# A change to a kernel

A Trainium2 kernel in Tile. Each change is traced through the code before it is run; then its result is given, and at the end why.

## The inputs

The reference program's inputs, by name, type and shape:

~~~text
L0_attn_x: float32 [16, 256, 128]
L0_attn_Wq: float32 [128, 128]
L0_attn_bq: float32 [128]
L0_attn_Wl: float32 [128, 32]
L0_attn_bl: float32 [32]
L0_attn_Wk: float32 [32, 128]
L0_attn_bk: float32 [128]
L0_attn_Wv: float32 [32, 128]
L0_attn_bv: float32 [128]
L0_attn_Wo: float32 [128, 128]
L0_attn_bo: float32 [128]
L0_ffn_Wqkv: float32 [6, 128, 3072]
L0_ffn_q_scale: float32 [6, 64]
L0_ffn_k_scale: float32 [6, 64]
L0_ffn_Wo: float32 [6, 1024, 128]
L0_ffn_ln_g: float32 [6, 128]
L0_ffn_ln_b: float32 [6, 128]
L0_ffn_W1: float32 [6, 128, 682]
L0_ffn_b1: float32 [6, 682]
L0_ffn_W2: float32 [6, 341, 128]
L0_ffn_b2: float32 [6, 128]
L1_attn_in_proj_w: float32 [644, 128]
L1_attn_conv_w: float32 [384, 4]
L1_attn_conv_b: float32 [384]
L1_attn_init_states: float32 [4, 64, 64]
L1_attn_dt_bias: float32 [4]
L1_attn_A_log: float32 [4]
L1_attn_D: float32 [4]
L1_attn_norm_w: float32 [256]
L1_attn_out_proj_w: float32 [128, 256]
L1_ffn_wqkv: float32 [2, 128, 1536]
L1_ffn_q_scale: float32 [2, 64]
L1_ffn_k_scale: float32 [2, 64]
L1_ffn_wo: float32 [2, 512, 128]
L1_ffn_ln_g: float32 [2, 128]
L1_ffn_ln_b: float32 [2, 128]
L1_ffn_w1: float32 [2, 128, 682]
L1_ffn_b1: float32 [2, 682]
L1_ffn_w2: float32 [2, 341, 128]
L1_ffn_b2: float32 [2, 128]
~~~

## The kernel

This version passes the check below. Parts that the changes do not touch are left out, as marked.

~~~python
from contextlib import ExitStack, contextmanager
import numpy as np
import concourse.bass as bass
import concourse.tile as tile
from concourse import mybir
from concourse._compat import with_exitstack
from concourse.masks import make_identity
F32 = mybir.dt.float32
BF16 = mybir.dt.bfloat16
I32 = mybir.dt.int32
AF = mybir.ActivationFunctionType
ALU = mybir.AluOpType
AX = mybir.AxisListType
P = 128
B = 16
S = 256
T = B * S
NBLK = T // P
TT = 512
NTT = T // TT
E = 64
HID = 341
CHUNKS = [(0, 128), (128, 128), (256, 85)]
HIDDEN = -1.0e30
EPS = 1e-5
class Stack:
    def __init__(self, ctx, tc):
        self.tc, self.nc = tc, tc.nc
        nc = tc.nc
        self.const = ctx.enter_context(tc.tile_pool(name="const", bufs=1))
        self.pools, self.wides = None, None
        self.small = ctx.enter_context(tc.tile_pool(name="small", bufs=4))
        self.norm = ctx.enter_context(tc.tile_pool(name="norm", bufs=2))
        self.n = 0
        c = self.const
        self.ident = c.tile([P, P], F32, name="ident")
        make_identity(nc, self.ident)
        self.mean_w = c.tile([P, P], F32, name="mean_w")
        nc.gpsimd.memset(self.mean_w, 1.0 / P)
        self.neg_half = c.tile([P, 32], F32, name="neg_half")
        nc.gpsimd.memset(self.neg_half, -0.5)
        self.tiny = c.tile([P, 32], F32, name="tiny")
        nc.gpsimd.memset(self.tiny, 1e-24)
        self.ident_bf = c.tile([P, P], BF16, name="ident_bf")
        nc.vector.tensor_copy(self.ident_bf, self.ident)
        self.center = c.tile([P, P], F32, name="center")
# ... lines 47 to 50 left out
    def banks(self):
        with ExitStack() as stack:
            pool = lambda kind: stack.enter_context(
                self.tc.tile_pool(name=f"ps_{kind}", bufs=2, space=bass.MemoryType.PSUM)
            )
            self.pools = {kind: pool(kind) for kind in ("mm", "s", "t", "o")}
            yield
            self.pools = None
    @contextmanager
    def pairs(self):
        with self.tc.tile_pool(name="ps_wide", bufs=1, space=bass.MemoryType.PSUM) as pool:
            self.wides = pool
            yield
            self.wides = None
    @contextmanager
    def resident_x(self, load):
        with self.tc.tile_pool(name="x", bufs=1) as pool:
            self.x = pool.tile([P, T], F32, name="x")
            if load:
                for t in range(NTT):
                    self.nc.sync.dma_start(self.x[:, bass.ts(t, TT)], self.xd[:, bass.ts(t, TT)])
            yield
            for t in range(NTT):
                self.nc.sync.dma_start(self.xd[:, bass.ts(t, TT)], self.x[:, bass.ts(t, TT)])
            self.x = None
    def wide(self, kind, what):
        return self.wides.tile([P, 1024], F32, tag=f"wide_{kind}", name=self.name(what))
    def ps(self, kind):
        if self.wides is not None:
            return self.wide(kind if kind in ("t", "o") else "t", kind)[:, 0:512]
        return self.pools[kind].tile([P, 512], F32, tag=kind, name=self.name(kind))
    def add_shifted(self, what, b, t0, n):
        for rows, off in ((slice(0, 64), 0), (slice(64, P), 1)):
            c0 = self.pad + t0 + off
            ys = self.y[rows, b, c0 : c0 + n]
            self.nc.vector.tensor_add(ys, ys, what[rows])
    def name(self, what):
        self.n += 1
        return f"{what}_{self.n}"
    def evac(self, out, in_):
        self.n += 1
        if self.n % 2:
            self.nc.vector.tensor_copy(out, in_)
        else:
            self.nc.scalar.copy(out, in_)
    def rsqrt(self, out, in_):
        self.nc.gpsimd.tensor_tensor(out, in_, self.neg_half[:, : in_.shape[1]], ALU.pow)
    def token_rsqrt_of_mean(self, squares, weight, eps):
        nc = self.nc
        n = squares[0].shape[1] // P
        ps = self.ps("o")
        for b in range(n):
            for i, sq in enumerate(squares):
                nc.tensor.matmul(
                    ps[:, b : b + 1],
                    sq[:, b * P : (b + 1) * P],
                    weight,
                    start=(i == 0),
                    stop=(i == len(squares) - 1),
                )
        var = self.small.tile([P, 4], F32, tag="var", name=self.name("var"))
        nc.vector.tensor_scalar_add(var[:, :n], ps[:, :n], eps)
        rstd = self.small.tile([P, 4], F32, tag="rstd", name=self.name("rstd"))
        self.rsqrt(rstd[:, :n], var[:, :n])
        pb = self.ps("mm")
        for b in range(n):
            nc.tensor.transpose(
                pb[:, b * P : (b + 1) * P], rstd[:, b : b + 1].to_broadcast([P, P]), self.ident
            )
        return pb
    def layernorm(self, out, h):
        nc = self.nc
        pm = self.ps("mm")
        nc.tensor.matmul(pm, self.mean_w, h, start=True, stop=True)
        cen = self.norm.tile([P, TT], F32, tag="cen", name=self.name("cen"))
        nc.vector.tensor_sub(cen, h, pm)
        sq = self.norm.tile([P, TT], F32, tag="sqn", name=self.name("sqn"))
        nc.gpsimd.tensor_mul(sq, cen, cen)
        pb = self.token_rsqrt_of_mean([sq], self.mean_w[:, 0:1], EPS)
        nc.vector.tensor_mul(out, cen, pb)
    def normed(self, out):
        for t in range(NTT):
            sl = bass.ts(t, TT)
            self.layernorm(out[:, sl], self.x[:, sl])
def load_x(k, x):
    nc = k.nc
    with k.tc.tile_pool(name="xload", bufs=1) as pool:
        xt = pool.tile([P, NBLK, P], F32, name="xt")
        src = x.rearrange("b s d -> (b s) d").rearrange("(c p) d -> p c d", p=P)
        for q in range(NTT):
            nc.sync.dma_start(xt[:, 4 * q : 4 * q + 4, :], src[:, 4 * q : 4 * q + 4, :])
        for q in range(NTT):
            pt = k.ps("t")
            for j in range(4):
                nc.tensor.transpose(pt[:, j * P : (j + 1) * P], xt[:, 4 * q + j, :], k.ident)
            k.evac(k.x[:, q * TT : (q + 1) * TT], pt)
@with_exitstack
def latent_attention(ctx: ExitStack, k: Stack, w):
    nc = k.nc
    H, D, LAT = 16, 8, 32
    SCALE = D**-0.5
    wp = ctx.enter_context(k.tc.tile_pool(name="la_w", bufs=1))
    work = ctx.enter_context(k.tc.tile_pool(name="la", bufs=2))
    deep = ctx.enter_context(k.tc.tile_pool(name="la_deep", bufs=3))
    wq = wp.tile([P, 4, 4, 32], F32, name="wq")
    wk = wp.tile([LAT, 4, 4, 32], F32, name="wk")
    bq = wp.tile([P, 4], F32, name="bq")
    bk = wp.tile([P, 4], F32, name="bk")
    for t in (wq, wk, bq, bk):
        nc.gpsimd.memset(t, 0.0)
    wl = wp.tile([P, LAT], F32, name="wl")
    wv = wp.tile([LAT, P], F32, name="wv")
    wo = wp.tile([P, P], F32, name="wo")
    bl = wp.tile([LAT, 1], F32, name="bl")
    bo = wp.tile([P, 1], F32, name="bo")
    bv = wp.tile([P, P], F32, name="bv")
    nc.sync.dma_start(wl, w["Wl"])
    nc.sync.dma_start(bl, w["bl"].unsqueeze(1))
    for g in range(4):
        cols = slice(32 * g, 32 * g + 32)
        nc.sync.dma_start(wq[:, g, :, 0:D], w["Wq"][:, cols].rearrange("p (r d) -> p r d", d=D))
        nc.sync.dma_start(wk[:, g, :, 0:D], w["Wk"][:, cols].rearrange("p (r d) -> p r d", d=D))
    for r in range(4):
        for bt, name in ((bq, "bq"), (bk, "bk")):
            nc.sync.dma_start(
                bt[32 * r : 32 * r + D, :],
                w[name].rearrange("(g r d) -> r d g", r=4, d=D)[r],
            )
    nc.sync.dma_start(wv, w["Wv"])
    nc.sync.dma_start(bv, w["bv"].partition_broadcast(P))
    nc.sync.dma_start(wo, w["Wo"])
    nc.sync.dma_start(bo, w["bo"].unsqueeze(1))
    xn = wp.tile([P, T], F32, name="xn")
    k.normed(xn)
    for t in range(NTT):
        sl = bass.ts(t, TT)
        pl = k.ps("mm")
        nc.tensor.matmul(pl[0:LAT, :], wl, xn[:, sl], start=True, stop=True)
        lat = work.tile([LAT, TT], F32, tag="lat", name=k.name("lat"))
        nc.scalar.activation(lat, pl[0:LAT, :], AF.Identity, bias=bl)
        qT = work.tile([P, 4, TT], F32, tag="qT", bufs=3, name=k.name("qT"))
        kT = work.tile([P, 4, TT], F32, tag="kT", name=k.name("kT"))
        for g in range(4):
            pq = k.ps("mm")
            nc.tensor.matmul(
                pq, wq[:, g].rearrange("p r d -> p (r d)"), xn[:, sl], start=True, stop=True
            )
            nc.vector.tensor_scalar(qT[:, g, :], pq, bq[:, g : g + 1], SCALE, ALU.add, ALU.mult)
            pk = k.ps("mm")
            nc.tensor.matmul(
                pk, wk[:, g].rearrange("p r d -> p (r d)"), lat, start=True, stop=True
            )
            nc.scalar.activation(kT[:, g, :], pk, AF.Identity, bias=bk[:, g : g + 1])
        v = work.tile([P, 4, P], F32, tag="v", name=k.name("v"))
        pv = k.ps("mm")
        for c in range(4):
            nc.tensor.matmul(
                pv[:, c * P : (c + 1) * P], lat[:, c * P : (c + 1) * P], wv, start=True, stop=True
            )
        nc.vector.tensor_add(
            v, pv.rearrange("p (c d) -> p c d", d=P), bv.unsqueeze(1).to_broadcast([P, 4, P])
        )
        oT = work.tile([P, TT], F32, tag="oT", name=k.name("oT"))
        pot = k.ps("mm")
        for c in range(4):
            s0 = (c // 2) * S
            po = k.ps("o")
            sums = k.small.tile([P, H], F32, tag="sums", name=k.name("sums"))
            for r in range(4):
                rows = slice(32 * r, 32 * r + D)
                for gp in range(2):
                    heads = [8 * gp + r, 8 * gp + 4 + r]
                    pss = k.ps("s").rearrange("p (h j) -> p h j", h=2)
                    for i in range(2):
                        nc.tensor.matmul(
                            pss[:, i, :],
                            qT[rows, 2 * gp + i, c * P : (c + 1) * P],
                            kT[rows, 2 * gp + i, s0 : s0 + S],
                            start=True,
                            stop=True,
                        )
                    nmax = k.small.tile([P, 2], F32, tag="nmax", name=k.name("nmax"))
                    nc.vector.tensor_reduce(nmax, pss, AX.X, ALU.max, negate=True)
                    pr = deep.tile([P, 2, S], F32, tag="pr", name=k.name("pr"))
                    for i, h in enumerate(heads):
                        nc.scalar.activation(
                            pr[:, i, :],
                            pss[:, i, :],
                            AF.Exp,
                            bias=nmax[:, i : i + 1],
                            accum_out=sums[:, h : h + 1],
                        )
                    pt = k.ps("t").rearrange("p (h j i) -> p h j i", h=2, j=2)
                    for i in range(2):
                        for j in range(2):
                            nc.tensor.transpose(
                                pt[:, i, j, :], pr[:, i, j * P : (j + 1) * P], k.ident
                            )
                    prT = deep.tile([P, 2, 2, P], F32, tag="prT", name=k.name("prT"))
                    k.evac(prT, pt)
                    for i, h in enumerate(heads):
                        for j in range(2):
                            nc.tensor.matmul(
                                po[:, h * D : (h + 1) * D],
                                prT[:, i, j, :],
                                v[:, (c // 2) * 2 + j, h * D : (h + 1) * D],
                                start=(j == 0),
                                stop=(j == 1),
                            )
            rs = k.small.tile([P, H], F32, tag="rs", name=k.name("rs"))
            nc.vector.reciprocal(rs, sums)
            o = work.tile([P, H, D], F32, tag="o", name=k.name("o"))
            nc.vector.tensor_mul(
                o,
                po[:, 0:P].rearrange("p (h d) -> p h d", d=D),
                rs.unsqueeze(2).to_broadcast([P, H, D]),
            )
            nc.tensor.transpose(
                pot[:, c * P : (c + 1) * P], o.rearrange("p h d -> p (h d)"), k.ident
            )
        k.evac(oT, pot)
        px = k.ps("mm")
        nc.tensor.matmul(px, wo, oT, start=True, stop=True)
        nc.vector.scalar_tensor_tensor(k.x[:, sl], px, bo, k.x[:, sl], ALU.add, ALU.add)
def window_mask(nc, once, W):
    raw = once.tile([P, 2, 2 * W], F32, name="mask_f32")
    nc.gpsimd.memset(raw, 0.0)
    for c in range(P // W):
        rows = raw[c * W : (c + 1) * W]
        for base, mult, step in ((0, -1, 1), (W, 1, -1)):
            nc.gpsimd.affine_select(
                out=rows,
                in_=rows,
                compare_op=ALU.is_ge,
                fill=HIDDEN,
                base=base,
                pattern=[[0, 2], [step, 2 * W]],
                channel_multiplier=mult,
            )
    nc.gpsimd.memset(raw[0:W, 0, 0:W], HIDDEN)
    mask = once.tile([P, 2, 2 * W], BF16, name="mask")
    nc.vector.tensor_copy(mask, raw)
    return mask
def rsqrt_of(k, n2, n):
    nc = k.nc
    x = k.small.tile([P, 32], F32, tag="rx", name=k.name("rx"))[:, 0:n]
    y = k.small.tile([P, 32], F32, tag="ry", name=k.name("ry"))[:, 0:n]
    t = k.small.tile([P, 32], F32, tag="rt", name=k.name("rt"))[:, 0:n]
    nc.vector.tensor_max(x, n2, k.tiny[:, 0:n])
    nc.vector.tensor_scalar(y.bitcast(I32), x.bitcast(I32), 1, None, ALU.logical_shift_right)
    nc.vector.tensor_scalar(
        y.bitcast(I32), y.bitcast(I32), -1.0, float(0x5F3759DF), ALU.mult, ALU.add
    )
    for _ in range(3):
        nc.gpsimd.tensor_mul(t, y, y)
        nc.gpsimd.tensor_mul(t, t, x)
        nc.gpsimd.tensor_scalar(t, t, -0.5, 1.5, ALU.mult, ALU.add)
        nc.gpsimd.tensor_mul(y, y, t)
    return y
class Attention:
    def __init__(self, k, pools, H, W, wqkv, wo, tab, mask, values):
        self.k, self.H, self.W = k, H, W
        self.work, self.deep = pools
        self.wqkv, self.wo, self.tab, self.mask = wqkv, wo, tab, mask
        self.NP = H // 2
        self.KS = 2 * W
        self.NC = P // W
        self.vt, self.vc = values
        self.rots, self.kT, self.qT, self.v, self.pr, self.prT, self.o, self.oT = (
            {} for _ in range(8)
        )
    def run(self):
        stages = (
            (0, self.scores),
            (2, self.project),
            (2, self.values),
            (0, self.weights),
            (1, self.transposes),
            (0, self.apply),
            (0, self.output),
        )
        for i in range(-2, NBLK):
            for ahead, stage in stages:
                if 0 <= i + ahead < NBLK:
                    stage(i + ahead)
    def project(self, n):
        k, nc, H, NP = self.k, self.k.nc, self.H, self.NP
        b, blk = divmod(n, 2)
        HE = H * E
        half = E // 2
        c0 = self.W + blk * P
        lhs = k.y[:, b, c0 : c0 + P]
        n2 = k.small.tile([P, 2, H], F32, tag="n2", name=k.name("n2"))
        rots = []
        for which in range(2):
            pq = k.wide("q", "pq")
            for c in range(HE // 512):
                col = which * HE + c * 512
                nc.tensor.matmul(
                    pq[:, c * 512 : (c + 1) * 512],
                    lhs,
                    self.wqkv[:, col : col + 512],
                    start=True,
                    stop=True,
                )
            pq = pq[:, 0:HE]
            sq = self.deep.tile([P, H, E], F32, tag="sq", name=k.name("sq"))
            nc.scalar.activation(sq.rearrange("p h e -> p (h e)"), pq, AF.Square)
            rot = self.work.tile([P, H, E], F32, tag=f"rot{which}", name=k.name("rot"))
            t2 = self.deep.tile([P, H, 2, half], F32, tag="t2", name=k.name("t2"))
            cos = self.tab[:, 2 * which, blk, :].unsqueeze(1)
            sin = self.tab[:, 2 * which + 1, blk, :].rearrange("p (i e) -> p i e", i=2)
            nc.vector.tensor_mul(
# ... lines 364 to 381 left out
    def transposes(self, n):
        k, nc, NP = self.k, self.k.nc, self.NP
        b, blk = divmod(n, 2)
        if blk == 0:
            self.kT[b] = self.work.tile([P, NP, S], F32, tag="kT", name=k.name("kT"))
        kT = self.kT[b]
        qT = self.qT[n] = self.work.tile([P, NP, P], F32, tag="qT", name=k.name("qT"))
        rots = self.rots.pop(n)
        for rot, dst in ((rots[0], qT), (rots[1], kT[:, :, blk * P : (blk + 1) * P])):
# ... lines 391 to 395 left out
    def values(self, n):
        k, nc, H, W = self.k, self.k.nc, self.H, self.W
        b, blk = divmod(n, 2)
        HE = H * E
        t0 = W + blk * P
        vt, vc = self.vt[n % 3], self.vc[n % 3]
        pv = k.wide("o", "pv")
        wv = self.wqkv[:, 2 * HE : 3 * HE]
# ... lines 404 to 407 left out
        G = wv.shape[1]
# ... lines 409 to 430 left out
    def scores(self, n):
        k, nc, W, NP, KS = self.k, self.k.nc, self.W, self.NP, self.KS
        b, blk = divmod(n, 2)
        qT, kT = self.qT.pop(n), self.kT[b]
        ps = k.wide("s", "s")
# ... lines 436 to 458 left out
        nm = k.small.tile([P, 2, NP], F32, tag="nm", name=k.name("nm"))
        nc.vector.tensor_reduce(nm, sc, AX.X, ALU.max, negate=True)
        pr = self.pr[n] = self.deep.tile([P, NP, 2, KS], F32, tag="pr", name=k.name("pr"))
# ... lines 462 to 466 left out
        pr = pr.rearrange("p c i j -> p (c i j)")
        nc.scalar.activation(pr, pr, AF.Exp)
    def weights(self, n):
        k, nc = self.k, self.k.nc
        pr = self.pr.pop(n).rearrange("p c i j -> p (c i j)")
        pt = k.wide("t", "pt").rearrange("p (g i) -> p g i", i=P)
        for g in range(8):
            nc.tensor.transpose(pt[:, g, :], pr[:, g * P : (g + 1) * P], k.ident)
        prT = self.prT[n] = self.deep.tile([P, 8, P], F32, tag="prT", name=k.name("prT"))
        nc.scalar.copy(prT, pt)
    def apply(self, n):
        k, nc, W, NP = self.k, self.k.nc, self.W, self.NP
        prT, v = self.prT.pop(n), self.v.pop(n)
        o = self.o[n] = self.deep.tile([P, NP, 2, E], F32, tag="o", name=k.name("o"))
        for c0 in range(0, NP, 4):
            po = k.wide("o", "po").rearrange("p (i n) -> p i n", i=2)[:, :, 0 : 4 * (E + 1)]
            po = po.rearrange("p i (c e) -> p i c e", e=E + 1)
            for c in range(4):
                for ch in range(self.NC):
                    for par in range(2):
                        if W == 64:
                            rows, g = slice(0, P), 2 * (c0 + c) + par
                        else:
                            rows, g = slice(64 * par, 64 * par + 64), c0 + c
                        nc.tensor.matmul(
                            po[ch * W : (ch + 1) * W, par, c, :],
                            prT[rows, g, ch * W : (ch + 1) * W],
                            v[rows, ch, g, :],
                            start=True,
                            stop=True,
                        )
            rs = k.small.tile([P, 2, 4], F32, tag="rs", name=k.name("rs"))
            nc.vector.reciprocal(rs, po[:, :, :, E])
            nc.vector.tensor_mul(
                o[:, c0 : c0 + 4].rearrange("p c i e -> p i c e"),
                po[:, :, :, 0:E],
                rs.unsqueeze(3).to_broadcast([P, 2, 4, E]),
            )
    def output(self, n):
        k, nc, NP = self.k, self.k.nc, self.NP
        b, blk = divmod(n, 2)
        if blk == 0:
            self.oT[b] = self.work.tile([P, NP, S], F32, tag="oT", bufs=1, name=k.name("oT"))
        oT, o = self.oT[b], self.o.pop(n)
        pt = k.wide("t", "pt")[:, 0 : NP * P].rearrange("p (c t) -> p c t", t=P)
# ... lines 512 to 516 left out
        py = k.wide("o", "py")[:, 0:S]
# ... lines 518 to 522 left out
def ffn_norm(k, deep, t):
    nc = k.nc
    h = k.y[:, 2 * t : 2 * t + 2, k.pad : k.pad + S]
    ps = k.wide("ts"[t % 2], "pm")
    pm, pv = ps[:, 0:TT], ps[:, TT : TT + 4]
    nc.tensor.matmul(pm.rearrange("p (n s) -> p n s", s=S), k.center, h, start=True, stop=True)
    sq = k.norm.tile([P, TT], F32, tag="sqn", name=k.name("sqn"))
    nc.scalar.activation(sq, pm, AF.Square)
    cen = k.norm.tile([P, TT], F32, tag="cen", name=k.name("cen"))
# ... lines 532 to 536 left out
    var = k.small.tile([P, 4], F32, tag="var", name=k.name("var"))
    nc.vector.tensor_scalar_add(var, pv, EPS)
    rstd = k.small.tile([P, 4], F32, tag="rstd", name=k.name("rstd"))
# ... lines 540 to 545 left out
    xn = deep.tile([P, TT], F32, tag="xn", name=k.name("xn"))
    nc.vector.tensor_mul(xn, cen, pb)
    return xn
def feed_forward(k, pools, w1, w2, b1, b2, t, xn):
    nc = k.nc
    work, deep = pools
    ga = work.tile([P, 3, TT], F32, tag="ga", bufs=1, name=k.name("ga"))
    for c, (c0, n) in enumerate(CHUNKS):
# ... lines 554 to 558 left out
        gl = deep.tile([P, TT], F32, tag="gl", name=k.name("gl"))
# ... lines 560 to 563 left out
    py = k.wide("o", "py")[:, 0:TT]
    for c, (_, n) in enumerate(CHUNKS):
        nc.tensor.matmul(py, w2[0:n, c, :], ga[0:n, c, :], start=(c == 0), stop=(c == 2))
    for rows, off in ((slice(0, 64), 0), (slice(64, P), 1)):
        c0 = k.pad + off
# ... lines 569 to 573 left out
def local_transformer(ctx: ExitStack, k: Stack, w, H, W, rope, depth, out=None):
    nc = k.nc
    NP = H // 2
    once = ctx.enter_context(k.tc.tile_pool(name=f"lt{W}_once", bufs=1))
    wp = ctx.enter_context(k.tc.tile_pool(name=f"lt{W}_w", bufs=2))
    work = ctx.enter_context(k.tc.tile_pool(name=f"lt{W}_work", bufs=2))
    deep = ctx.enter_context(k.tc.tile_pool(name=f"lt{W}_deep", bufs=2))
    pools = (work, deep)
    k.pad = W
    k.y = once.tile([P, B, W + S + 1], F32, name="y")
    nc.gpsimd.memset(k.y[:, :, 0 : W + 1], 0.0)
    mask = window_mask(nc, once, W)
    rt = once.tile([P, 4, 2, E], F32, name="rt")
    for i in range(4):
        nc.sync.dma_start(rt[:, i], rope[i].rearrange("(c p) e -> p c e", p=P))
    cols = {}
    for name in ("ln_g", "ln_b", "b2"):
        cols[name] = once.tile([P, depth], F32, name=f"c_{name}")
        nc.sync.dma_start(cols[name], w[name].rearrange("l p -> p l"))
    b1 = once.tile([P, depth, 6], F32, name="b1")
    for i in range(6):
        c0, n = CHUNKS[i % 3]
# ... lines 596 to 598 left out
    vt = [once.tile([P, groups, 8, E + 1], F32, name=f"vt{i}") for i in range(3)]
    vc = [once.tile([P, P // W, 8, E + 1], F32, name=f"vc{i}") for i in range(3)]
# ... lines 601 to 603 left out
    for t in range(NTT):
        xn = deep.tile([P, TT], F32, tag="xn", name=k.name("xn"))
        xt = deep.tile([P, TT], F32, tag="xt", name=k.name("xt"))
        nc.sync.dma_start(xt, k.xd[:, bass.ts(t, TT)])
        k.layernorm(xn, xt)
        for rows, off in ((slice(0, 64), 0), (slice(64, P), 1)):
# ... lines 610 to 613 left out
    for l in range(depth):
        wqkv = wp.tile([P, 3 * H * E], F32, tag="wqkv", bufs=1, name=k.name("wqkv"))
# ... lines 616 to 618 left out
        sc = wp.tile([P, 4, E], F32, tag="sc", name=k.name("sc"))
# ... lines 620 to 625 left out
        wo = wp.tile([P, NP, P], F32, tag="wo", bufs=1, name=k.name("wo"))
        nc.sync.dma_start(wo, w["wo"][l].rearrange("(c p) d -> p c d", p=P))
        w1 = wp.tile([P, 2 * HID], F32, tag="w1", name=k.name("w1"))
        nc.sync.dma_start(w1, w["w1"][l])
        w2 = wp.tile([P, 3, P], F32, tag="w2", name=k.name("w2"))
        for c, (c0, n) in enumerate(CHUNKS):
            nc.sync.dma_start(w2[0:n, c, :], w["w2"][l, c0 : c0 + n, :])
        nc.vector.tensor_scalar_mul(sc[:, 0:2], sc[:, 0:2], 8.0)
        tab = wp.tile([P, 4, 2, E], F32, tag="tab", name=k.name("tab"))
        nc.vector.tensor_mul(tab, rt, sc.unsqueeze(2).to_broadcast([P, 4, 2, E]))
        pb = k.wide("o", "pb")[:, 0:6]
        bl = wp.tile([P, 6], F32, tag="bl", name=k.name("bl"))
# ... lines 638 to 656 left out
    for t in range(NTT):
        xt = deep.tile([P, TT], F32, tag="xt", name=k.name("xt"))
        nc.sync.dma_start(xt, k.xd[:, bass.ts(t, TT)])
        for rows, off in ((slice(0, 64), 0), (slice(64, P), 1)):
# ... lines 661 to 665 left out
        pt = k.wide("t", "pt")[:, 0:TT]
        for j in range(4):
            nc.tensor.transpose(pt[:, j * P : (j + 1) * P], xt[:, j * P : (j + 1) * P], k.ident)
        ot = deep.tile([P, 4, P], F32, tag="xn", name=k.name("ot"))
        k.evac(ot.rearrange("p c d -> p (c d)"), pt)
        dst = out.rearrange("b s d -> (b s) d").rearrange("(c p) d -> p c d", p=P)
        nc.sync.dma_start(dst[:, 4 * t : 4 * t + 4, :], ot)
@with_exitstack
def mamba(ctx: ExitStack, k: Stack, w):
    nc = k.nc
    H, DI, NC = 4, 256, 3
    TAPS = 4
    once = ctx.enter_context(k.tc.tile_pool(name="mb_once", bufs=1))
    work = ctx.enter_context(k.tc.tile_pool(name="mb_work", bufs=2))
    deep = ctx.enter_context(k.tc.tile_pool(name="mb_deep", bufs=3))
    tri = once.tile([P, 3, P], F32, name="tri")
# ... lines 682 to 693 left out
    gt = once.tile([P, P], F32, name="gt")
# ... lines 695 to 698 left out
    mean_w = once.tile([P, 1], F32, name="mb_mean_w")
# ... lines 700 to 702 left out
    win = once.tile([P, n_full + 1, P], F32, name="win")
# ... lines 704 to 707 left out
    wout = once.tile([P, DI], F32, name="wout")
    nc.sync.dma_start(wout, w["out_proj_w"])
    cw = once.tile([P, NC, TAPS], F32, name="cw")
    nc.sync.dma_start(cw, w["conv_w"].rearrange("(c p) k -> p c k", p=P))
    cb = once.tile([P, NC], F32, name="cb")
    nc.sync.dma_start(cb, w["conv_b"].rearrange("(c p) -> p c", p=P))
    nw = once.tile([P, 2], F32, name="nw")
    nc.sync.dma_start(nw, w["norm_w"].rearrange("(c p) -> p c", p=P))
    dcol = once.tile([P, 2], F32, name="dcol")
    init = once.tile([P, 2, P], F32, name="init")
    nc.gpsimd.memset(init, 0.0)
    for h in range(H):
        rows = slice(64 * (h % 2), 64 * (h % 2) + 64)
        nc.sync.dma_start(dcol[rows, h // 2 : h // 2 + 1], w["D"][h : h + 1].partition_broadcast(64))
        nc.sync.dma_start(init[rows, h // 2, rows], w["init_states"][h])
    dt_bias = once.tile([P, H], F32, name="dt_bias")
    nc.sync.dma_start(dt_bias, w["dt_bias"].partition_broadcast(P))
    a_neg = once.tile([P, H], F32, name="a_neg")
# ... lines 726 to 728 left out
    winT = once.tile([P, n_in], F32, name="winT")
    for c in range(n_full + 1):
        n = P if c < n_full else H
        pt = k.ps("t")
        nc.tensor.transpose(pt[:, 0:n], win[0:n, c, :], k.ident[0:n, 0:n])
        k.evac(winT[:, c * P : c * P + n], pt[:, 0:n])
    woutT = once.tile([P, 2, P], F32, name="woutT")
    initT = once.tile([P, 2, P], F32, name="initT")
    for src, dst in ((wout.rearrange("p (c d) -> p c d", d=P), woutT), (init, initT)):
        pt = k.ps("t")
# ... lines 739 to 741 left out
    xn = once.tile([P, T], F32, name="xn")
    k.normed(xn)
    sz = once.tile([P, 2, T], F32, name="sz")
    xc = once.tile([P, 2, T], F32, name="xc")
    bT = once.tile([E, T], F32, name="bT")
    cT = once.tile([P, T], F32, name="cT")
    dt = once.tile([P, NBLK, H], F32, name="dt")
    for t in range(NTT):
        sl = bass.ts(t, TT)
        for c in range(2):
            pz = k.ps("mm")
            nc.tensor.matmul(pz, winT[:, c * P : (c + 1) * P], xn[:, sl], start=True, stop=True)
            nc.scalar.activation(sz[:, c, sl], pz, AF.Silu)
        for c in range(NC):
# ... lines 756 to 759 left out
            acc = deep.tile([P, 2, S], F32, tag="acc", name=k.name("acc"))
# ... lines 761 to 791 left out
    u, z, z2, s = (once.tile([P, n], F32, name=f"sp_{i}") for i in "uzqs")
# ... lines 793 to 805 left out
    a = once.tile([P, NBLK, H], F32, name="a")
    nc.vector.tensor_mul(a, dt, a_neg.unsqueeze(1).to_broadcast([P, NBLK, H]))
    for b in range(B):
        sl = slice(b * S, (b + 1) * S)
# ... lines 810 to 813 left out
        cbm = work.tile([P, 3 * P], F32, tag="cbm", name=k.name("cbm"))
        nc.vector.tensor_mul(cbm, tri, pc[:, 0 : 3 * P])
        xdt = work.tile([P, 2, H, E], F32, tag="xdt", name=k.name("xdt"))
        for i in range(2):
            pt = k.ps("t")
            for c in range(2):
                nc.tensor.transpose(pt[:, c * P : (c + 1) * P], xc[:, c, toks[i]], k.ident)
            nc.vector.tensor_mul(
                xdt[:, i],
                pt[:, 0:DI].rearrange("p (h e) -> p h e", e=E),
                dt[:, 2 * b + i, :].unsqueeze(2).to_broadcast([P, H, E]),
            )
        y2 = work.tile([P, 2, S], F32, tag="y2", name=k.name("y2"))
        sqs = []
        for c in range(2):
            pcs = k.ps("mm")[:, 0:S]
            sums = []
            for i in range(2):
                ab = deep.tile([P, 2, E], F32, tag=f"ab{i}", name=k.name("ab"))
                nc.gpsimd.tensor_copy(
                    ab, a[:, 2 * b + i, 2 * c : 2 * c + 2].unsqueeze(2).to_broadcast([P, 2, E])
                )
                sums.append(ab.rearrange("p h e -> p (h e)"))
            nc.tensor.matmul(pcs, sums[0], tri[:, 0:S], start=True, stop=False)
            nc.tensor.matmul(pcs[:, P:S], sums[1], tri[:, 0:P], start=False, stop=True)
            ce = work.tile([P, S], F32, tag="ce", name=k.name("ce"))
            nc.scalar.activation(ce, pcs, AF.Exp)
            nc.gpsimd.tensor_mul(ce, ce, cT[:, sl])
            py = k.ps("o")[:, 0:S]
            nc.tensor.matmul(py, initT[:, c, :], ce, start=True, stop=False)
            for i in range(2):
                h = 2 * c + i
                a0, a1 = (a[:, 2 * b + j, h : h + 1] for j in range(2))
                w0 = deep.tile([P, P], F32, tag="w0", name=k.name("w0"))
                w1 = deep.tile([P, P], F32, tag="w1", name=k.name("w1"))
                nc.vector.tensor_scalar_mul(w0, gt, a0)
                nc.vector.tensor_scalar_mul(w1, gt, a1)
                pseg = k.ps("s")
                nc.tensor.matmul(pseg[:, 0:S], w0, tri[:, 0:S], start=True, stop=False)
                nc.tensor.matmul(
                    pseg[:, P:S], a1.to_broadcast([P, P]), tri[:, 0:P], start=False, stop=True
                )
                nc.tensor.matmul(pseg[:, S : 3 * P], w1, tri[:, 0:P], start=True, stop=True)
                g = deep.tile([P, 3 * P], F32, tag="g", name=k.name("g"))
                nc.scalar.activation(g, pseg[:, 0 : 3 * P], AF.Exp)
                nc.gpsimd.tensor_mul(g, g, cbm)
                rows = slice(64 * i, 64 * i + 64)
                nc.tensor.matmul(py[rows, :], xdt[:, 0, h, :], g[:, 0:S], start=False, stop=False)
                nc.tensor.matmul(
                    py[rows, P:S], xdt[:, 1, h, :], g[:, S : 3 * P], start=False, stop=True
                )
            nc.vector.scalar_tensor_tensor(
                y2[:, c, :], xc[:, c, sl], dcol[:, c : c + 1], py, ALU.mult, ALU.add
            )
            nc.vector.tensor_mul(y2[:, c, :], y2[:, c, :], sz[:, c, sl])
            sq = deep.tile([P, S], F32, tag="sq", name=k.name("sq"))
            nc.gpsimd.tensor_mul(sq, y2[:, c, :], y2[:, c, :])
            sqs.append(sq)
        pb = k.token_rsqrt_of_mean(sqs, mean_w, EPS)
        po = k.ps("mm")[:, 0:S]
        for c in range(2):
            nc.vector.scalar_tensor_tensor(
                y2[:, c, :], y2[:, c, :], nw[:, c : c + 1], pb[:, 0:S], ALU.mult, ALU.mult
            )
            nc.tensor.matmul(po, woutT[:, c, :], y2[:, c, :], start=(c == 0), stop=(c == 1))
        nc.vector.tensor_add(k.x[:, sl], k.x[:, sl], po)
def rotary(window):
    half = np.arange(0, E, 2, dtype=np.float32)
    inv_freq = (1.0 / np.float32(10000.0) ** (half / np.float32(E))).astype(np.float32)
    pos = np.arange(S, dtype=np.float32)
    freqs = pos[:, None] * inv_freq[None, :]
    freqs = np.concatenate([freqs, freqs], -1).astype(np.float64)
    base = (half.astype(np.float64) + 0.4 * E) / (1.4 * E)
    scale = base[None, :] ** ((pos.astype(np.float64) - S // 2) / (window // 2))[:, None]
    scale = np.concatenate([scale, scale], -1)
    sign = np.where(np.arange(E) < E // 2, -1.0, 1.0)
    cos, sin = np.cos(freqs), np.sin(freqs) * sign
    return np.stack([cos * scale, sin * scale, cos / scale, sin / scale]).astype(np.float32)
@with_exitstack
def tile_kernel(ctx: ExitStack, tc: tile.TileContext, a, out):
    k = Stack(ctx, tc)
    part = lambda prefix, **names: {
        n: a[prefix + names.get(n, n)]
        for n in ("wqkv", "q_scale", "k_scale", "wo", "ln_g", "ln_b", "w1", "b1", "w2", "b2")
    }
    every = lambda prefix: {n[len(prefix) :]: v for n, v in a.items() if n.startswith(prefix)}
    upper = part("L0_ffn_", wqkv="Wqkv", wo="Wo", w1="W1", w2="W2")
    with k.banks(), k.resident_x(False):
        load_x(k, a["L0_attn_x"])
        latent_attention(k, every("L0_attn_"))
    with k.pairs():
        local_transformer(k, upper, 16, 32, a["rope32"], 6)
    with k.banks(), k.resident_x(True):
        mamba(k, every("L1_attn_"))
    with k.pairs():
        local_transformer(k, part("L1_ffn_"), 8, 64, a["rope64"], 2, out)
def kernel(**inputs):
    import concourse.bacc as bacc
    from concourse.bass_utils import run_bass_kernel_spmd
    nc = bacc.Bacc("TRN2", target_bir_lowering=False, num_devices=1)
    arrays, aps = {}, {}
    given = dict(inputs, rope32=rotary(32), rope64=rotary(64))
    for name, value in given.items():
        value = np.ascontiguousarray(value)
        arrays[f"in_{name}"] = value
        aps[name] = nc.dram_tensor(
            f"in_{name}", value.shape, mybir.dt.from_np(value.dtype), kind="ExternalInput"
        ).ap()
    out = nc.dram_tensor("out", (B, S, P), F32, kind="ExternalOutput").ap()
    with tile.TileContext(nc) as tc:
        tile_kernel(tc, aps, out)
    return run_bass_kernel_spmd(nc, [arrays], core_ids=[0]).results[0]["out"]
~~~

## The check

Each version is built for the chip and then run in the instruction-level simulator with its race detector on. The run must end, and the outputs must be finite and agree with the reference within bounds. A version can fail by a data race, a semaphore race, a deadlock, NaN or inf, wrong values, a read of memory that it has not written, or a refusal by the build. The simulator fills memory that was never written with NaN and refuses most reads of bytes that still belong to an earlier tile. Tile gives a tile its slot at its first write; tiles of one tag take their slots in the order in which the code first writes them, while other ready work may be reordered; a deadlock over slots is found when the kernel is built. The race detector takes semaphore waits and drains, with what follows from them, as order. Queue order serves between TensorE's matmuls and transposes, except in the row-tile case below; on another engine it does not order a compute instruction's write after an earlier compute instruction's read, whatever the distance. It also counts as data races, when nothing orders them, two engines on one PSUM bank and 32-partition quadrant, reads included; two matmuls from different row tiles of one tiling mode into one bank and quadrant; and two Pool instructions in which different Q7 cores both read or both write the same 16 partitions, the cores being counted from each operand's start partition. A wait on an engine's compute instruction covers its earlier compute instructions. Most reads of SBUF or PSUM bytes last written under another tensor's name are refused, padding included.

## Change 1, to the kernel above

~~~diff
--- before.py
+++ after.py
@@ -132,146 +132,229 @@
         for t in range(NTT):
             sl = bass.ts(t, TT)
             self.layernorm(out[:, sl], self.x[:, sl])
-def load_x(k, x):
-    nc = k.nc
-    with k.tc.tile_pool(name="xload", bufs=1) as pool:
-        xt = pool.tile([P, NBLK, P], F32, name="xt")
-        src = x.rearrange("b s d -> (b s) d").rearrange("(c p) d -> p c d", p=P)
-        for q in range(NTT):
-            nc.sync.dma_start(xt[:, 4 * q : 4 * q + 4, :], src[:, 4 * q : 4 * q + 4, :])
-        for q in range(NTT):
-            pt = k.ps("t")
-            for j in range(4):
-                nc.tensor.transpose(pt[:, j * P : (j + 1) * P], xt[:, 4 * q + j, :], k.ident)
-            k.evac(k.x[:, q * TT : (q + 1) * TT], pt)
 @with_exitstack
-def latent_attention(ctx: ExitStack, k: Stack, w):
+def latent_attention(ctx: ExitStack, k: Stack, w, x_in):
     nc = k.nc
     H, D, LAT = 16, 8, 32
     SCALE = D**-0.5
     wp = ctx.enter_context(k.tc.tile_pool(name="la_w", bufs=1))
     work = ctx.enter_context(k.tc.tile_pool(name="la", bufs=2))
-    deep = ctx.enter_context(k.tc.tile_pool(name="la_deep", bufs=3))
-    wq = wp.tile([P, 4, 4, 32], F32, name="wq")
-    wk = wp.tile([LAT, 4, 4, 32], F32, name="wk")
-    bq = wp.tile([P, 4], F32, name="bq")
-    bk = wp.tile([P, 4], F32, name="bk")
-    for t in (wq, wk, bq, bk):
-        nc.gpsimd.memset(t, 0.0)
+    psum = lambda name, bufs: ctx.enter_context(
+        k.tc.tile_pool(name=name, bufs=bufs, space=bass.MemoryType.PSUM)
+    )
+    ps_s, ps_st, ps_o, ps_m = psum("la_s", 2), psum("la_st", 2), psum("la_o", 1), psum("la_m", 1)
+    bank = lambda: ps_m.tile([P, 512], F32, tag="m", name=k.name("m"))
+    wq = wp.tile([P, P], F32, name="wq")
+    wk = wp.tile([LAT, P], F32, name="wk")
     wl = wp.tile([P, LAT], F32, name="wl")
     wv = wp.tile([LAT, P], F32, name="wv")
     wo = wp.tile([P, P], F32, name="wo")
+    bq, bk, bo = (wp.tile([P, 1], F32, name=n) for n in ("bq", "bk", "bo"))
     bl = wp.tile([LAT, 1], F32, name="bl")
-    bo = wp.tile([P, 1], F32, name="bo")
     bv = wp.tile([P, P], F32, name="bv")
-    nc.sync.dma_start(wl, w["Wl"])
-    nc.sync.dma_start(bl, w["bl"].unsqueeze(1))
-    for g in range(4):
-        cols = slice(32 * g, 32 * g + 32)
-        nc.sync.dma_start(wq[:, g, :, 0:D], w["Wq"][:, cols].rearrange("p (r d) -> p r d", d=D))
-        nc.sync.dma_start(wk[:, g, :, 0:D], w["Wk"][:, cols].rearrange("p (r d) -> p r d", d=D))
-    for r in range(4):
-        for bt, name in ((bq, "bq"), (bk, "bk")):
-            nc.sync.dma_start(
-                bt[32 * r : 32 * r + D, :],
-                w[name].rearrange("(g r d) -> r d g", r=4, d=D)[r],
-            )
-    nc.sync.dma_start(wv, w["Wv"])
-    nc.sync.dma_start(bv, w["bv"].partition_broadcast(P))
-    nc.sync.dma_start(wo, w["Wo"])
-    nc.sync.dma_start(bo, w["bo"].unsqueeze(1))
-    xn = wp.tile([P, T], F32, name="xn")
-    k.normed(xn)
-    for t in range(NTT):
+    for t, name in ((wl, "Wl"), (wq, "Wq"), (wk, "Wk"), (wv, "Wv"), (wo, "Wo")):
+        nc.scalar.dma_start(t, w[name])
+    for t, name in ((bl, "bl"), (bq, "bq"), (bk, "bk"), (bo, "bo")):
+        nc.scalar.dma_start(t, w[name].unsqueeze(1))
+    nc.scalar.dma_start(bv, w["bv"].partition_broadcast(P))
+    qa = [wp.tile([P, 4, TT], F32, name=f"qa{i}") for i in range(3)]
+    ka = [wp.tile([P, 4, TT], F32, name=f"ka{i}") for i in range(3)]
+    va = [wp.tile([P, 4, H, 32], F32, name=f"va{i}") for i in range(3)]
+    for i in range(3):
+        nc.vector.memset(qa[i], 0.0)
+        nc.vector.memset(ka[i], 0.0)
+        nc.gpsimd.memset(va[i][:, :, :, 2 * D :], 0.0)
+        nc.gpsimd.memset(va[i][:, :, :, D : 2 * D], 1.0)
+    row = wp.tile([4, 2, TT], F32, name="row")
+    nc.gpsimd.memset(row[:, 0], 0.0)
+    nc.gpsimd.memset(row[:, 1], 1.0)
+    for i in range(3):
+        nc.sync.dma_start(ka[i][D::32], row[:, 1:2].to_broadcast([4, 4, TT]))
+    xt = wp.tile([P, NBLK, P], F32, name="xt")
+    src = x_in.rearrange("b s d -> (b s) d").rearrange("(c p) d -> p c d", p=P)
+    for q in range(NTT):
+        nc.sync.dma_start(xt[:, 4 * q : 4 * q + 4, :], src[:, 4 * q : 4 * q + 4, :])
+    def rows_of(r, g):
+        return slice(32 * r + g * D, 32 * r + (g + 1) * D)
+    def prepare(t):
         sl = bass.ts(t, TT)
-        pl = k.ps("mm")
-        nc.tensor.matmul(pl[0:LAT, :], wl, xn[:, sl], start=True, stop=True)
-        lat = work.tile([LAT, TT], F32, tag="lat", name=k.name("lat"))
-        nc.scalar.activation(lat, pl[0:LAT, :], AF.Identity, bias=bl)
-        qT = work.tile([P, 4, TT], F32, tag="qT", bufs=3, name=k.name("qT"))
-        kT = work.tile([P, 4, TT], F32, tag="kT", name=k.name("kT"))
-        for g in range(4):
-            pq = k.ps("mm")
-            nc.tensor.matmul(
-                pq, wq[:, g].rearrange("p r d -> p (r d)"), xn[:, sl], start=True, stop=True
-            )
-            nc.vector.tensor_scalar(qT[:, g, :], pq, bq[:, g : g + 1], SCALE, ALU.add, ALU.mult)
-            pk = k.ps("mm")
-            nc.tensor.matmul(
-                pk, wk[:, g].rearrange("p r d -> p (r d)"), lat, start=True, stop=True
-            )
-            nc.scalar.activation(kT[:, g, :], pk, AF.Identity, bias=bk[:, g : g + 1])
-        v = work.tile([P, 4, P], F32, tag="v", name=k.name("v"))
-        pv = k.ps("mm")
+        ps = bank()
+        for j in range(4):
+            nc.tensor.transpose(ps[:, j * P : (j + 1) * P], xt[:, 4 * t + j, :], k.ident)
+        nc.scalar.copy(k.x[:, sl], ps)
+        yield
+        ps = bank()
+        nc.tensor.matmul(ps, k.center, k.x[:, sl], start=True, stop=True)
+        sq = k.norm.tile([P, TT], F32, tag="sqn", name=k.name("sqn"))
+        nc.scalar.activation(sq, ps, AF.Square)
+        cen = k.norm.tile([P, TT], F32, tag="cen", name=k.name("cen"))
+        nc.scalar.copy(cen, ps)
+        yield
+        ps = bank()
         for c in range(4):
             nc.tensor.matmul(
-                pv[:, c * P : (c + 1) * P], lat[:, c * P : (c + 1) * P], wv, start=True, stop=True
-            )
+                ps[:, c : c + 1], sq[:, bass.ts(c, P)], k.mean_w[:, 0:1], start=True, stop=True
+            )
+        var = k.small.tile([P, 4], F32, tag="var", name=k.name("var"))
+        nc.vector.tensor_scalar_add(var, ps[:, 0:4], EPS)
+        rstd = k.small.tile([P, 4], F32, tag="rstd", name=k.name("rstd"))
+        k.rsqrt(rstd, var)
+        yield
+        ps = bank()
+        for c in range(4):
+            nc.tensor.transpose(
+                ps[:, bass.ts(c, P)], rstd[:, c : c + 1].to_broadcast([P, P]), k.ident
+            )
+        xn = work.tile([P, TT], F32, tag="xn", name=k.name("xn"))
+        nc.vector.tensor_mul(xn, cen, ps)
+        yield
+        ps = bank()
+        nc.tensor.matmul(ps[0:LAT], wl, xn, start=True, stop=True)
+        lat = work.tile([LAT, TT], F32, tag="lat", name=k.name("lat"))
+        nc.scalar.activation(lat, ps[0:LAT], AF.Identity, bias=bl)
+        yield
+        q, kk = (work.tile([P, TT], F32, tag=i, name=k.name(i)) for i in "qk")
+        ps = bank()
+        nc.tensor.matmul(ps, wq, xn, start=True, stop=True)
+        nc.vector.tensor_scalar(q, ps, bq, SCALE, ALU.add, ALU.mult)
+        queues = (nc.sync, nc.gpsimd) if t == 0 else (nc.sync, nc.sync)
+        def spread(src, dst):
+            for r in range(4):
+                for g in range(4):
+                    queues[g % 2].dma_start(dst[32 * r : 32 * r + D, g], src[rows_of(r, g)])
+        nc.sync.dma_start(qa[t % 3][D::32], row[:, 0:1].to_broadcast([4, 4, TT]))
+        spread(q, qa[t % 3])
+        yield
+        ps = bank()
+        nc.tensor.matmul(ps, wk, lat, start=True, stop=True)
+        nc.scalar.activation(kk, ps, AF.Identity, bias=bk)
+        spread(kk, ka[t % 3])
+        yield
+        ps = bank()
+        for c in range(4):
+            nc.tensor.matmul(ps[:, bass.ts(c, P)], lat[:, bass.ts(c, P)], wv, start=True, stop=True)
         nc.vector.tensor_add(
-            v, pv.rearrange("p (c d) -> p c d", d=P), bv.unsqueeze(1).to_broadcast([P, 4, P])
-        )
-        oT = work.tile([P, TT], F32, tag="oT", name=k.name("oT"))
-        pot = k.ps("mm")
-        for c in range(4):
-            s0 = (c // 2) * S
-            po = k.ps("o")
-            sums = k.small.tile([P, H], F32, tag="sums", name=k.name("sums"))
+            va[t % 3][:, :, :, 0:D],
+            ps.rearrange("p (c h d) -> p c h d", c=4, d=D),
+            bv.rearrange("p (h d) -> p h d", d=D).unsqueeze(1).to_broadcast([P, 4, H, D]),
+        )
+    nms, oss, weights, outs = {}, {}, {}, {}
+    def maximum(m):
+        b, i = divmod(m, 8)
+        blk, rp, gp = i // 4, i // 2 % 2, i % 2
+        t, c0 = b // 2, (b % 2) * S
+        q, key = qa[t % 3], ka[t % 3]
+        cols = slice(c0 + blk * P, c0 + (blk + 1) * P)
+        if i % 4 == 0:
+            nms[b, blk] = k.small.tile([P, 4, 4], F32, tag="nm", name=k.name("nm"))
+        nm = nms[b, blk]
+        tiles = [ps_s.tile([P, 2, S], F32, tag="s", name=k.name("s")) for _ in range(2)]
+        for g in range(2):
+            for r in range(2):
+                rows = slice(32 * (2 * rp + r), 32 * (2 * rp + r) + 32)
+                nc.tensor.matmul(
+                    tiles[r][:, g, :],
+                    q[rows, 2 * gp + g, cols],
+                    key[rows, 2 * gp + g, c0 : c0 + S],
+                    start=True,
+                    stop=True,
+                )
+        for r in range(2):
+            nc.vector.tensor_reduce(
+                nm[:, 2 * gp : 2 * gp + 2, 2 * rp + r], tiles[r], AX.X, ALU.max, negate=True
+            )
+    def subtract(m):
+        b, i = divmod(m, 8)
+        blk, g = divmod(i, 4)
+        if g != 3:
+            return
+        t, c0 = b // 2, (b % 2) * S
+        nm = nms.pop((b, blk))
+        ps = bank()
+        for g in range(4):
+            nc.tensor.transpose(ps[0:4, bass.ts(g, P)], nm[:, g, :], k.ident)
+        nmT = work.tile([4, 4, P], F32, tag="nmT", name=k.name("nmT"))
+        nc.scalar.copy(nmT.rearrange("r g t -> r (g t)"), ps[0:4])
+        nc.scalar.dma_start(qa[t % 3][D::32, :, c0 + blk * P : c0 + (blk + 1) * P], nmT)
+    def weigh(m):
+        b, i = divmod(m, 8)
+        g, rp = divmod(i, 2)
+        t, c0 = b // 2, (b % 2) * S
+        ps = ps_st.tile([P, 1024], F32, tag="st", name=k.name("st"))
+        st = ps.rearrange("p (r j i) -> p r j i", r=2, j=2)
+        for j in range(2):
+            for r in range(2):
+                rows = slice(32 * (2 * rp + r), 32 * (2 * rp + r) + 32)
+                nc.tensor.matmul(
+                    st[:, r, j, :],
+                    ka[t % 3][rows, g, c0 + j * P : c0 + (j + 1) * P],
+                    qa[t % 3][rows, g, c0 : c0 + S],
+                    start=True,
+                    stop=True,
+                )
+        pT = work.tile([P, 2, 2, S], F32, tag="pT", bufs=4, name=k.name("pT"))
+        nc.scalar.activation(pT.rearrange("p r j i -> p (r j i)"), ps, AF.Exp)
+        weights[m] = pT
+    def apply(m):
+        b, i = divmod(m, 8)
+        g, rp = divmod(i, 2)
+        t, c0 = b // 2, (b % 2) * S
+        if rp == 0:
+            return
+        pTs = weights.pop(m - 1), weights.pop(m)
+        po = ps_o.tile([P, 512], F32, tag="o", name=k.name("o"))
+        for j in range(2):
             for r in range(4):
-                rows = slice(32 * r, 32 * r + D)
-                for gp in range(2):
-                    heads = [8 * gp + r, 8 * gp + 4 + r]
-                    pss = k.ps("s").rearrange("p (h j) -> p h j", h=2)
-                    for i in range(2):
-                        nc.tensor.matmul(
-                            pss[:, i, :],
-                            qT[rows, 2 * gp + i, c * P : (c + 1) * P],
-                            kT[rows, 2 * gp + i, s0 : s0 + S],
-                            start=True,
-                            stop=True,
-                        )
-                    nmax = k.small.tile([P, 2], F32, tag="nmax", name=k.name("nmax"))
-                    nc.vector.tensor_reduce(nmax, pss, AX.X, ALU.max, negate=True)
-                    pr = deep.tile([P, 2, S], F32, tag="pr", name=k.name("pr"))
-                    for i, h in enumerate(heads):
-                        nc.scalar.activation(
-                            pr[:, i, :],
-                            pss[:, i, :],
-                            AF.Exp,
-                            bias=nmax[:, i : i + 1],
-                            accum_out=sums[:, h : h + 1],
-                        )
-                    pt = k.ps("t").rearrange("p (h j i) -> p h j i", h=2, j=2)
-                    for i in range(2):
-                        for j in range(2):
-                            nc.tensor.transpose(
-                                pt[:, i, j, :], pr[:, i, j * P : (j + 1) * P], k.ident
-                            )
-                    prT = deep.tile([P, 2, 2, P], F32, tag="prT", name=k.name("prT"))
-                    k.evac(prT, pt)
-                    for i, h in enumerate(heads):
-                        for j in range(2):
-                            nc.tensor.matmul(
-                                po[:, h * D : (h + 1) * D],
-                                prT[:, i, j, :],
-                                v[:, (c // 2) * 2 + j, h * D : (h + 1) * D],
-                                start=(j == 0),
-                                stop=(j == 1),
-                            )
-            rs = k.small.tile([P, H], F32, tag="rs", name=k.name("rs"))
-            nc.vector.reciprocal(rs, sums)
-            o = work.tile([P, H, D], F32, tag="o", name=k.name("o"))
-            nc.vector.tensor_mul(
-                o,
-                po[:, 0:P].rearrange("p (h d) -> p h d", d=D),
-                rs.unsqueeze(2).to_broadcast([P, H, D]),
-            )
-            nc.tensor.transpose(
-                pot[:, c * P : (c + 1) * P], o.rearrange("p h d -> p (h d)"), k.ident
-            )
-        k.evac(oT, pot)
-        px = k.ps("mm")
-        nc.tensor.matmul(px, wo, oT, start=True, stop=True)
+                nc.tensor.matmul(
+                    po[32 * r : 32 * r + 32, 0:S],
+                    va[t % 3][:, 2 * (b % 2) + j, 4 * g + r, :],
+                    pTs[r // 2][:, r % 2, j, :],
+                    start=(j == 0),
+                    stop=(j == 1),
+                )
+        if i == 1 and b % 2 == 0:
+            oss[t] = work.tile([P, 4, TT], F32, tag="os", name=k.name("os"))
+        nc.scalar.copy(oss[t][:, g, c0 : c0 + S], po[:, 0:S])
+    def gather(t):
+        os = oss.pop(t)
+        o = work.tile([P, TT], F32, tag="of", name=k.name("of"))
+        sums = work.tile([P, TT], F32, tag="sums", name=k.name("sums"))
+        for dst, first in ((sums, D), (o, 0)):
+            for r in range(4):
+                rows = slice(32 * r + first, 32 * r + first + D)
+                for g in range(4):
+                    queue = nc.sync if g == 3 or (t == NTT - 1 and g == 2) else nc.gpsimd
+                    queue.dma_start(dst[rows_of(r, g)], os[rows, g])
+        outs[t] = o, sums
+    def finish(t):
+        sl = bass.ts(t, TT)
+        o, sums = outs.pop(t)
+        nc.vector.reciprocal(sums, sums)
+        nc.vector.tensor_mul(o, o, sums)
+        px = bank()
+        nc.tensor.matmul(px, wo, o, start=True, stop=True)
         nc.vector.scalar_tensor_tensor(k.x[:, sl], px, bo, k.x[:, sl], ALU.add, ALU.add)
+    for _ in prepare(0):
+        pass
+    AHEAD = 12
+    for m in range(-AHEAD, 8 * B + 2):
+        at = m + AHEAD
+        if at == 0 or (at % 16 == 12 and at // 16 + 2 < NTT):
+            steps = prepare(1 if at == 0 else at // 16 + 2)
+        if 0 <= m < 8 * B:
+            weigh(m)
+        if at < 8 * B:
+            maximum(at)
+        next(steps, None)
+        if 1 <= at <= 8 * B:
+            subtract(at - 1)
+        if 1 <= m <= 8 * B:
+            apply(m - 1)
+        if m % 16 == 1 and m > 16:
+            gather(m // 16 - 1)
+        if m % 16 == 15 and m > 16:
+            finish(m // 16 - 1)
+    finish(NTT - 1)
 def window_mask(nc, once, W):
     raw = once.tile([P, 2, 2 * W], F32, name="mask_f32")
     nc.gpsimd.memset(raw, 0.0)
@@ -898,9 +981,8 @@
     }
     every = lambda prefix: {n[len(prefix) :]: v for n, v in a.items() if n.startswith(prefix)}
     upper = part("L0_ffn_", wqkv="Wqkv", wo="Wo", w1="W1", w2="W2")
-    with k.banks(), k.resident_x(False):
-        load_x(k, a["L0_attn_x"])
-        latent_attention(k, every("L0_attn_"))
+    with k.resident_x(False):
+        latent_attention(k, every("L0_attn_"), a["L0_attn_x"])
     with k.pairs():
         local_transformer(k, upper, 16, 32, a["rope32"], 6)
     with k.banks(), k.resident_x(True):
@@ -913,6 +995,10 @@
     nc = bacc.Bacc("TRN2", target_bir_lowering=False, num_devices=1)
     arrays, aps = {}, {}
     given = dict(inputs, rope32=rotary(32), rope64=rotary(64))
+    order = np.arange(P).reshape(4, 4, 8).transpose(1, 0, 2).ravel()
+    for name, axis in (("Wq", 1), ("bq", 0), ("Wk", 1), ("bk", 0), ("Wo", 0)):
+        name = f"L0_attn_{name}"
+        given[name] = np.take(np.asarray(given[name]), order, axis)
     for name, value in given.items():
         value = np.ascontiguousarray(value)
         arrays[f"in_{name}"] = value
~~~

### Trace

1. Hunks in order.
- `load_x` is removed; its load and transposes move into `latent_attention`.
- Setup: PSUM pools `la_s`, `la_st`, `la_o`, `la_m`; dense `wq`, `wk`; three each of `qa`, `ka` `[P,4,TT]` and `va` `[P,4,H,32]`; `row`; DMAs with destination `[D::32]`.
- `prepare`: transposes, layernorm, projections, `spread` DMAs.
- `maximum`, `subtract`, `weigh`, `apply`, `gather`, `finish`, and the driver loop with `AHEAD = 12`.
- `tile_kernel` drops `k.banks()` for this phase.
- `kernel` permutes `Wq`, `bq`, `Wk`, `bk`, `Wo` by `order`.

2. PSUM space. `la_s` has 2 one-bank tiles, `la_st` 2 tiles of `[P,1024]` fp32 (4 banks), `la_o` 1, `la_m` 1. The total is 8 banks of 8. No new code calls `k.ps`; `k.rsqrt` uses SBUF only.

3. SBUF per partition, in KiB. `x` 16, `xt` 16, `qa`+`ka`+`va` 9×8 = 72, `row` 4, weights about 2.5. Work: `xn`, `lat`, `q`, `k`, `nmT`, `of`, `sums` 4 each = 28, `pT` 4×4 = 16, `os` 16, together 60. `norm` 8, constants and small tiles a few. About 185 against about 208 usable.

4. Is `ka[i][D::32]` a legal DMA destination? It names partitions 8, 40, 72, 104, so dim 0 steps 32 rows. The Trainium skill, "DMA: Bandwidth & Descriptors", states that the partition comes from dim 0 only and warns against later dims that step whole partitions. Here the later dims `[4, TT]` stay inside the row. The source `row[:, 1:2].to_broadcast` repeats elements, which that page permits for a source. Whether a DMA's dim 0 may step 32 partitions, the Trainium skill does not say; this stays an open risk.

5. Layout. `order[32r+8g+d] = 32g+8r+d`, so row `32r+8g+d` of `q` belongs to head `4g+r`. `spread` moves `rows_of(r, g)` to `dst[32r:32r+8, g]`. Row `32r+8` holds 1.0 in `ka` and 0 or the negated maximum in `qa`; rows 9 to 31 of each group are zero from the memsets. `apply` takes `va[..., 4*g+r, :]`, in the original head order of `Wv`: columns 0-7 values, 8-15 ones, 16-31 zeros. So `po` rows `32r..32r+7` carry the weighted values and rows `32r+8..32r+15` the sums. `gather` returns them to `rows_of(r, g)`, which matches the permuted rows of `Wo`. `nm[:, g, :]` transposes to `[r, token]`, and `nmT` is `[r, g, t]`, the shape of its destination.

6. Is `prepare` finished before it is read? It has 7 yields, so 8 `next` calls complete it. `prepare(1)` runs at = 0..7. `prepare(2)` runs at = 12..19, `prepare(3)` 28..35, `prepare(7)` 92..99; at = 108 gives 8, not below `NTT`. `maximum` first reads tile t at at = 16t, after `prepare(t)` ends, at 16t−13 for t from 2 on and at 7 for t = 1. No generator is replaced early.

7. Does `prepare(t)` overwrite buffers that tile t−3 still needs? It starts at at = 16t−20, that is m = 16t−32. `qa` is written in the sixth segment (m = 16t−27), `ka` at 16t−26, `va` at 16t−25. The last `weigh` of tile t−3 is m = 16t−33 and its last `apply` is issued at m = 16t−32. For t = 3: last reads at m = 15 and 16, writes at 21, 22, 23. Program order is correct and Tile draws the edges.

8. Is the maximum in place before `weigh`? Batch b: `maximum(8b+7)` at at = 8b+7, `subtract(8b+7)` at at = 8b+8, that is m = 8b−4; `weigh(8b)` comes at m = 8b. `subtract(8b+3)` writes only the columns of block 0, and later `maximum` calls read other columns. The zero DMA in `prepare` resets row 8 over all 512 columns before `maximum` reads it on reuse.

9. Slots. `pT`: at odd m+1, `weigh(m+1)` is written before `apply(m)` pops m−1 and m, so three are live of four. `os`: created by `apply(16t+1)`, gathered at m = 16t+17, the next created at m = 16t+18. `gather(7)` runs at m = 129, the last trip of `range(-12, 130)`, after `apply(127)` at m = 128; `finish(7)` follows the loop, and `finish(6)` runs at m = 127. `bank()` has one slot, and every bank's readers are issued inside the segment that takes it. `cen` outlives two yields, with two slots and one live. No cycle forms.

10. Row tiles within one instruction group. In `maximum`, `tiles[r]` takes only row tile `2*rp+r`, and the two tiles are two banks. In `weigh`, `st[:, r]` spans columns 512r to 512r+511, one bank per r; each matmul writes 256 columns inside it. On slot reuse, the next writer waits on the release, which follows the VectorE or ScalarE reader, which waited on the earlier matmuls.

11. Accumulation in `apply`. The four r groups share a bank but write partitions `32r:32r+32`. The Trainium skill, "PSUM — Partial Sum Buffer", states that the start flag clears bits only over the quadrants written and that groups in different quadrants of one bank are independent. j = 0 starts each group, j = 1 adds. All use the full 128 rows, so one row tile.

12. Two engines on one bank. In `prepare` both readers of the centred product are ScalarE (`activation`, `copy`); each other bank has one reading engine. `ps[0:4]` in `subtract` is fully written by four transposes, and `po[:, 0:S]` on all 128 partitions.

13. Pool neighbours. The `va` memsets start at partition 0 and the `row` memsets cover partitions 0-3 from 0, so core k always serves partitions 16k onward. `rsqrt` is the same. GpSimd DMAs cast nothing and touch no PSUM.

14. Unwritten reads and finiteness. `va[..., 0:D]` is written in the last segment before `apply`. `os` is written for all g and both halves by `apply` with rp = 1. `sums` includes the term at the maximum, about exp(0) = 1, so the reciprocal is finite. `k.center` is filled in lines of `__init__` that are left out.

15. DMA against DMA. The row DMAs and `spread` touch disjoint partitions of one tensor. The maximum DMA rewrites bytes of the zero DMA, with `maximum` matmuls between them in the data flow: matmul waits on the zero DMA, and `nmT` descends from that matmul.

16. Weighing. No printed line gives a fault certain on any schedule. The riskiest new access is the partition-stepped DMA `qa[t % 3][D::32, ...]`: a refusal by the build ranks first, a missed dependency on it second. Its ordering is closed by the edges that Tile draws on `qa` between `nc.scalar.dma_start(qa[...], nmT)` and `weigh(8b)`, which comes four trips later in program order. The forecast is a pass.

Verdict before the run: it passes the check (chance of passing: 66 in 100).

### Result

The version passed the check. It also gave the right result on a Trainium2 chip.

## Why change 1 passed

A near version failed with a data race:

~~~text
PsumBankConflict: PSUM bank conflict (core 0): PE WRITE(s_18_240) and the earlier PE WRITE(s_18_240) both use PSUM bank 0, partitions 0-31, and nothing orders them: the earlier instruction is PE instruction #35 and engine PE is only synchronized with PE instructions through #33. PSUM collision: two Tensor Engine matmuls from different row tiles (stationary operands at SBUF partitions 0 and 32, tiling mode 32x128) write the same PSUM bank quadrant (partitions 0-127 and 0-127) without ordering. The PE array runs different row tiles of one tiling mode concurrently; on trn2 this is NRT error 1004 (PSUM_COLLISION) at 4 or more fp32 columns per matmul and silently wrong sums at 1-2 columns.
[cut]
~~~

From that version to this one:

~~~diff
--- before.py
+++ after.py
@@ -242,21 +242,25 @@
     def maximum(m):
         b, i = divmod(m, 8)
-        blk, g = divmod(i, 4)
+        blk, rp, gp = i // 4, i // 2 % 2, i % 2
         t, c0 = b // 2, (b % 2) * S
         q, key = qa[t % 3], ka[t % 3]
         cols = slice(c0 + blk * P, c0 + (blk + 1) * P)
-        if g == 0:
+        if i % 4 == 0:
             nms[b, blk] = k.small.tile([P, 4, 4], F32, tag="nm", name=k.name("nm"))
         nm = nms[b, blk]
-        for rp in range(2):
-            ps = ps_s.tile([P, 512], F32, tag="s", name=k.name("s"))
-            ps = ps.rearrange("p (r j) -> p r j", r=2)
+        tiles = [ps_s.tile([P, 2, S], F32, tag="s", name=k.name("s")) for _ in range(2)]
+        for g in range(2):
             for r in range(2):
                 rows = slice(32 * (2 * rp + r), 32 * (2 * rp + r) + 32)
                 nc.tensor.matmul(
-                    ps[:, r, :], q[rows, g, cols], key[rows, g, c0 : c0 + S], start=True, stop=True
+                    tiles[r][:, g, :],
+                    q[rows, 2 * gp + g, cols],
+                    key[rows, 2 * gp + g, c0 : c0 + S],
+                    start=True,
+                    stop=True,
                 )
+        for r in range(2):
             nc.vector.tensor_reduce(
-                nm[:, g, 2 * rp : 2 * rp + 2], ps, AX.X, ALU.max, negate=True
+                nm[:, 2 * gp : 2 * gp + 2, 2 * rp + r], tiles[r], AX.X, ALU.max, negate=True
             )
     def subtract(m):
~~~

The easiest break was in `maximum`, whose matmuls take 32-row operands starting at partitions 0, 32, 64 or 96, hence different row tiles. The Trainium skill, "PSUM — Partial Sum Buffer", states that different row tiles may not write one bank at the same time; the check's text says queue order does not serve across row tiles.

The near version allocated one `ps_s.tile([P, 512], ...)`, a single bank, and wrote `ps[:, r, :]` for r = 0 and 1, columns 0-255 and 256-511. With rp = 0 the stationary operands `q[rows, g, cols]` start at partitions 0 and 32, which is the pair the message names, both writing `s_18_240` in bank 0. The two matmuls are adjacent with no wait between them. That version on a chip: not run; the message predicts error 1004 from 4 columns up, and these write 256.

The line that keeps it right is `tiles = [ps_s.tile([P, 2, S], ...) for _ in range(2)]` with output `tiles[r][:, g, :]`. Each tile is 512 fp32, one bank, and both are live, so each bank receives only row tile `2*rp+r`; its two halves now differ in g. `weigh` gets the same separation from `st[:, r, j, :]` over two banks. Reused slots wait on the `tensor_reduce` or `activation` reader.

The trace in hindsight. Step 10 decided it: `tiles[r]` takes one row tile per bank, and `st[:, r]` spans one bank per r. Step 9 has the parity wrong: `apply(m)` pops its two `pT` tiles when m is odd, so the trip m+1 that issues it is even; the count of three live tiles of four holds. The result settles step 4's open doubt and step 16's two ranked risks: the build accepted the `[D::32]` DMA destinations, the race detector reported nothing on them, and the chip gave right values. It also settles step 3, whose SBUF total of about 185 KiB included an estimate for small and constant tiles. Step 14 rested on left-out lines of `__init__` for the contents of `k.center`. Step 16 named the stepped DMA as the riskiest access; the near version's failure lay at the row tiles of step 10.

To carry over. When a change packs matmuls with 32-row operands into PSUM, list for each bank the start partitions of the stationary operands that write it. Different row tiles of one tiling mode need different banks or quadrants, or a wait or an explicit drain between them; disjoint columns of one bank and quadrant do not suffice.
